# Adapter-routed per-sequence matrix product with residual, sorted into tiles

A Trainium2 kernel in raw Bass, and a series of changes to it. Each change is traced through the code, then its result is given.

DVE and PE sort the 128 sequences by adapter into 32 to 39 tiles of four sequences, and write tables of the sequence in each slot and the weight rank of each tile. SP loads most `x` tiles and ACT most of the weights; the identity is added to each weight, so that one product also gives the residual, and ACT and DVE split both operands into `hi` and `lo` parts. PE sums the `hi·hi`, `hi·lo` and `lo·hi` products of each tile in one of four PSUM banks, `out_ps`, and ACT copies the bank to one of eight `out_tile` buffers. Pool stores tiles 0 to 30 by indirect DMA, and SP and ACT store the four sequences of each later tile directly. Each engine runs its own program, ordered by hand-placed semaphores, and tiles from 32 on sit in `If` blocks on the tile count.

## The reference

~~~python
import numpy as np
import jax
import jax.numpy as jnp
def _softmax(x, axis=-1):
    return jax.nn.softmax(x, axis=axis)
def _gelu(x):
    return jax.nn.gelu(x, approximate=True)
def _silu(x):
    return jax.nn.silu(x)
def _sigmoid(x):
    return jax.nn.sigmoid(x)
def _layernorm(x, axis=-1, eps=1e-05):
    m = jnp.mean(x, axis=axis, keepdims=True)
    v = jnp.var(x, axis=axis, keepdims=True)
    return (x - m) / jnp.sqrt(v + eps)
def _scatter_add(tgt, idx, src, axis=0):
    return tgt.at[idx].add(src)
def _segment_sum(src, seg, n):
    return jax.ops.segment_sum(src, seg, n)
kernel_name = 'mk_cond_resid_d1_seqx_r8_a8d91d'
def setup_inputs(seed: int=0):
    np.random.seed(seed)
    _w = jnp.asarray
    def _rec_inputs():
        import jax
        import jax.numpy as jnp
        _rk = jax.random.key(seed)
        x = -0.000125 + 0.9999 * jax.random.normal(jax.random.fold_in(_rk, 1), (128, 32, 512), jnp.float32)
        _lenS = 32 - jax.random.randint(jax.random.fold_in(_rk, 7), (128,), 0, max(1, 32 // 4) + 1, jnp.int32)
        _lenS2 = 32 - jax.random.randint(jax.random.fold_in(_rk, 8), (128,), 0, max(1, 32 // 4) + 1, jnp.int32)
        itok_B_3_7 = jax.random.randint(jax.random.fold_in(_rk, 11), (128,), 3, 8, jnp.int32)
        return (x, itok_B_3_7)
    x, itok_B_3_7 = _rec_inputs()
    def _L0_cond_setup():
        import jax, jax.numpy as jnp
        import numpy as np
        MAX_LORAS, OUT, IN = (8, 512, 512)
        B, S = (4, 256)
        key = jax.random.key(seed)
        k1, k2, k3 = jax.random.split(key, 3)
        x = jax.random.normal(k1, (B, S, IN), dtype=jnp.float32)
        weight = jax.random.normal(k2, (MAX_LORAS, OUT, IN), dtype=jnp.float32) * 0.02
        adapter_ids = jax.random.randint(k3, (B,), 0, MAX_LORAS, dtype=jnp.int32)
        return {'x': x, 'weight': weight, 'adapter_ids': adapter_ids}
    _L0_cond_all = _L0_cond_setup()
    _L0_cond_in = {k: v for k, v in _L0_cond_all.items() if k in ('weight',)}
    del _L0_cond_all
    return {'x': x, 'itok_B_3_7': itok_B_3_7, 'L0_cond_weight': _L0_cond_in['weight']}
def reference(x, itok_B_3_7, L0_cond_weight):
    import jax
    import jax.numpy as jnp
    def _L0_cond_ref(x, weight, adapter_ids):
        import jax, jax.numpy as jnp
        import numpy as np
        MAX_LORAS, OUT, IN = (8, 512, 512)
        B, S = (4, 256)
        w = weight[adapter_ids]
        return jnp.einsum('bsi,boi->bso', x, w)
    x = x + _L0_cond_ref(x, L0_cond_weight, itok_B_3_7)
    return x
_drawn_inputs = setup_inputs
def setup_inputs(seed=0):
    import zlib
    import numpy as np
    out = dict(_drawn_inputs(seed))
    spreads = {}
    factors = {}
    for name, (base, spread) in spreads.items():
        noise = np.random.default_rng([zlib.crc32(name.encode()), seed]).standard_normal(out[name].shape)
        drawn = base * np.exp(spread * noise) if base else spread * noise
        out[name] = jnp.asarray(drawn.astype(out[name].dtype))
    for name, factor in factors.items():
        out[name] = (out[name] * factor).astype(out[name].dtype)
    return out
~~~

## The kernel

This version passes the check below.

~~~python
from contextlib import ExitStack
import numpy as np
import concourse.bass as bass
from concourse import mybir
from concourse.alu_op_type import AluOpType as ALU
B, S, D, ADAPTERS = 128, 32, 512, 8
P = 128
SEQS = P // S
MIN_TILES = B // SEQS
FIRST_TILES = 2
MAX_TILES = FIRST_TILES + (B + (ADAPTERS - 1) * (SEQS - 1)) // SEQS
SLOTS = SEQS * MAX_TILES
CHUNKS = D // P
W_PITCH = D + 64
X_BUFS = 10
XT_BUFS = 4
W_BUFS = 2
NEEDED_FROM = (0, 2, 7, 11, 15, 20, 24, 28)
OUT_BANKS = 4
OUT_BUFS = 8
LEAD = XT_BUFS
TAIL_FROM = 31
PAIR = 2
NEXT_SLOTS = 6 * SEQS
FIRST_ADAPTER = ADAPTERS - 1
FIRST_KEY = 2048
POOL_TILE = 3
WARM = 2 * P
WARM_UPS = (8, 1, 7, 3, 6)
FIRST_ORDER = (("hi", "hi", 0), ("hi", "lo", 0), ("hi", "hi", 1), ("hi", "lo", 1), ("hi", "hi", 2), ("lo", "hi", 0),
               ("lo", "hi", 1), ("lo", "hi", 2), ("hi", "lo", 2), ("hi", "hi", 3), ("lo", "hi", 3), ("hi", "lo", 3))
NO_ROW = B * S
TAIL_SLOTS = SLOTS - SEQS * TAIL_FROM
KEY = ADAPTERS
MAX_KEY = B * KEY + ADAPTERS - 1 + FIRST_KEY
IN_TABLE = "the table is written from slots that the program has counted itself, all below this bound"
def routed_adapter_kernel(nc, x_t, ids, w_t, out):
    f32, f32r, bf16, i32 = (mybir.dt.float32, mybir.dt.float32r, mybir.dt.bfloat16, mybir.dt.int32)
    COPY = mybir.ActivationFunctionType.Copy
    SP_ENGINE, ACT_ENGINE, POOL_ENGINE = mybir.EngineType.SP, mybir.EngineType.Activation, mybir.EngineType.Pool
    out_rows = out.rearrange("b s d -> (b s) d")
    ctx = ExitStack()
    with ctx:
        def sb(name, shape, dt):
            return ctx.enter_context(nc.sbuf_tensor(name, shape, dt))
        def ps(name, shape, dt):
            return ctx.enter_context(nc.psum_tensor(name, shape, dt))
        def sem(name):
            return ctx.enter_context(nc.semaphore(name))
        w_hi = sb("w_hi", [P, ADAPTERS, CHUNKS, D], f32r)
        w_lo = sb("w_lo", [P, ADAPTERS, CHUNKS, D], f32r)
        w_raw = [sb(f"w_raw{n}", [P, CHUNKS, D], f32) for n in range(W_BUFS)]
        x_raw = [sb(f"x_raw{n}", [P, SEQS, CHUNKS, S], f32) for n in range(X_BUFS)]
        xt_hi = [sb(f"xt_hi{n}", [P, CHUNKS, SEQS, S], f32r) for n in range(XT_BUFS)]
        xt_lo = [sb(f"xt_lo{n}", [P, CHUNKS, SEQS, S], f32r) for n in range(XT_BUFS)]
        out_tile = [sb(f"out_tile{n}", [P, D], f32) for n in range(OUT_BUFS)]
        row_of = sb("row_of", [P, MAX_TILES], i32)
        at_of = sb("at_of", [1, SLOTS], i32)
        spare = sb("spare", [1, TAIL_SLOTS], f32)
        seq_to = sb("seq_to", [1, TAIL_SLOTS], i32)
        rank_of_tile = sb("rank_of_tile", [1, MAX_TILES], i32)
        tile_count = sb("tile_count", [1, 1], i32)
        tail_count = sb("tail_count", [1, 1], i32)
        identity = sb("identity", [P, CHUNKS, P], f32)
        earlier = sb("earlier", [P, P], bf16)
        ones = nc.const_aps.tensor(1.0, [P, WARM], bf16)
        own_weight = sb("own_weight", [P, 2 * ADAPTERS], f32)
        adapter_no = sb("adapter_no", [P, 2 * ADAPTERS], f32)
        ids_row = sb("ids_row", [1, B], i32)
        from_end = sb("from_end", [1, B], f32)
        first_from_end = sb("first_from_end", [1, B], f32)
        first_at = sb("first_at", [1, FIRST_TILES * SEQS], i32)
        sum_base = sb("sum_base", [1, 2 * ADAPTERS], bf16)
        least_tiles = sb("least_tiles", [P, ADAPTERS], f32)
        place_no = sb("place_no", [P, SLOTS], f32)
        to_end = sb("to_end", [P, P], bf16)
        row_in_seq = sb("row_in_seq", [P, 1], i32)
        row_base = sb("row_base", [P, 1], f32)
        ids_bf = sb("ids_bf", [1, B], bf16)
        own = sb("own", [P, 2 * ADAPTERS], bf16)
        tiles_i = sb("tiles_i", [P, ADAPTERS], i32)
        sorted_key = sb("sorted_key", [1, ADAPTERS], i32)
        masked = sb("masked", [P, ADAPTERS], f32)
        own_key = sb("own_key", [P, 1], f32)
        own_rank = sb("own_rank", [P, 1], f32)
        own_rank_b = sb("own_rank_b", [P, 1], bf16)
        first_tile = sb("first_tile", [P, 1], f32)
        place = sb("place", [P, 1], f32)
        in_slot = sb("in_slot", [P, SLOTS], bf16)
        tiles_f = sb("tiles_f", [1, 1], f32)
        warm = sb("warm", [1, 1], f32)
        out_ps = [ps(f"out_ps{n}", [P, D], f32) for n in range(OUT_BANKS)]
        earlier_ps = ps("earlier_ps", [P, ADAPTERS + 1], f32)
        slot_ps = ps("slot_ps", [P, SLOTS], f32)
        rank_ps = ps("rank_ps", [1, MAX_TILES], f32)
        warm_ps = ps("warm_ps", [P, WARM], f32)
        count_ps = out_ps[OUT_BANKS - 1]
        sums, keys, counts = (count_ps[:, 0:2 * ADAPTERS], count_ps[:, 0:ADAPTERS], count_ps[:, ADAPTERS:2 * ADAPTERS])
        is_own = own[:, ADAPTERS:2 * ADAPTERS]
        ids_ps = earlier_ps[:, ADAPTERS:ADAPTERS + 1]
        ids_row_loaded = sem("ids_row_loaded")
        ids_cast = sem("ids_cast")
        ids_turned = sem("ids_turned")
        constants_ready = sem("constants_ready")
        identity_clean = sem("identity_clean")
        own_ready = sem("own_ready")
        first_found = sem("first_found")
        earlier_counted = sem("earlier_counted")
        counts_ready = sem("counts_ready")
        ranks_ready = sem("ranks_ready")
        slots_ready = sem("slots_ready")
        slots_summed = sem("slots_summed")
        seqs_ready = sem("seqs_ready")
        rows_ready = sem("rows_ready")
        tables_ready = sem("tables_ready")
        route_step = sem("route_step")
        x_loaded = [sem(f"x_loaded{n}") for n in range(X_BUFS)]
        pool_x_loaded = sem("pool_x_loaded")
        x0_rest_loaded = sem("x0_rest_loaded")
        w0_loaded = [sem(f"w0_loaded{c}") for c in range(CHUNKS)]
        w1_loaded = [sem(f"w1_loaded{c}") for c in range(CHUNKS)]
        w_loaded = [sem(f"w_loaded{n}") for n in range(W_BUFS)]
        x0_half_ready = sem("x0_half_ready")
        x_hi_ready = sem("x_hi_ready")
        x_lo_ready = sem("x_lo_ready")
        w0_plus_one = sem("w0_plus_one")
        w_plus_one = sem("w_plus_one")
        w_hi_ready = sem("w_hi_ready")
        w_lo_ready = sem("w_lo_ready")
        product_ready = sem("product_ready")
        out_copied = sem("out_copied")
        stored = [sem(f"stored{n}") for n in range(OUT_BUFS)]
        tail_stored = sem("tail_stored")
        all_stored = sem("all_stored")
        CONSTANTS = {"from_end": 1, "adapter_no": 2, "own_weight": 4, "earlier": 7, "sum_base": 8, "to_end": 9, "place_no": 10,
                     "least_tiles": 12, "row_in_seq": 13, "identity": 14}
        def load_rank_0(eng, chunks):
            for c in chunks:
                eng.dma_start(w_raw[0][:, c, :], w_t[FIRST_ADAPTER, c, :, 0:D]).then_inc(w0_loaded[c], 16)
        def wait_w_loaded(eng, rank, c):
            if rank == 0:
                eng.wait_ge(w0_loaded[c], 16)
            elif rank == 1:
                eng.wait_ge(w1_loaded[c], 16)
            else:
                eng.wait_ge(w_loaded[rank % W_BUFS], 16 * (rank // W_BUFS))
        def weight_steps(t):
            if t == NEEDED_FROM[1] - 1:
                return [(1, c) for c in range(CHUNKS)]
            return [(j, c) for j in range(2, ADAPTERS) for c in range(CHUNKS) if t == NEEDED_FROM[j] - 2 + c // 2]
        def weight_loads(t):
            return [j for j in range(2, ADAPTERS) if t == NEEDED_FROM[j] - 5]
        def add_one(eng, j, chunks):
            diagonal = w_raw[j % W_BUFS][:, :, :].rearrange("p c (k o) -> p (c k) o", o=P)[
                :, chunks.start * (CHUNKS + 1):(chunks.stop - 1) * (CHUNKS + 1) + 1:CHUNKS + 1, :]
            return eng.tensor_tensor(diagonal, diagonal, identity[:, chunks, :], ALU.add)
        def values_of(engine, table, columns, highest):
            _, values = nc.values_load_multi_w_load_instructions(
                table[0:1, columns], engines=[engine], min_val=0, max_val=highest,
                skip_runtime_bounds_check_because=IN_TABLE)
            return values
        def load_x(eng, n, m, b, loaded=None):
            eng.dma_start(x_raw[n][:, m, :, :], x_t[bass.ds(b, 1), :, :, :].rearrange("b p c r -> (b p) c r")
                          ).then_inc(x_loaded[n] if loaded is None else loaded, 16)
        def store(eng, n, m, b):
            eng.dma_start(out[bass.ds(b, 1), :, :].rearrange("b s d -> (b s) d"),
                          out_tile[n][S * m:S * m + S, :]).then_inc(tail_stored, 16)
        def conditional(eng, t, tiles):
            return eng.If(tiles > t)
        block = ctx.enter_context(nc.Block())
        @block.sync
        def _(sp):
            sp.dma_start(ids_row[:, :], ids.rearrange("(o b) -> o b", o=1)).then_inc(ids_row_loaded, 16)
            load_rank_0(sp, (1, 3))
            def load_tile(t, values):
                n = t % X_BUFS
                if t >= X_BUFS:
                    sp.wait_ge(x_lo_ready, t - X_BUFS + 1)
                for m, b in enumerate(values):
                    load_x(sp, n, m, b)
            def load_pair(t):
                values = values_of(SP_ENGINE, at_of, slice(SEQS * t, SEQS * (t + PAIR)), B)
                for i in range(PAIR):
                    load_tile(t + i, values[SEQS * i:SEQS * i + SEQS])
            sp.wait_ge(first_found, 1)
            first = values_of(SP_ENGINE, first_at, slice(0, FIRST_TILES * SEQS), B)
            load_tile(0, first[0:2])
            load_tile(1, first[SEQS:2 * SEQS])
            sp.wait_ge(seqs_ready, 1)
            load_tile(2, values_of(SP_ENGINE, at_of, slice(2 * SEQS, 3 * SEQS), B))
            load_pair(4)
            sp.wait_ge(seqs_ready, 2)
            for t in range(NEXT_SLOTS // SEQS, MIN_TILES, PAIR):
                load_pair(t)
            sp.wait_ge(tables_ready, 2)
            tiles = sp.value_load(tile_count[0:1, 0:1], min_val=MIN_TILES, max_val=MAX_TILES)
            for t in range(MIN_TILES, MAX_TILES):
                with conditional(sp, t, tiles):
                    load_tile(t, values_of(SP_ENGINE, at_of, slice(SEQS * t, SEQS * t + SEQS), B))
            tail = values_of(SP_ENGINE, seq_to, slice(0, TAIL_SLOTS // 2), B + TAIL_SLOTS - 1)
            def store_tile(t):
                sp.wait_ge(out_copied, t + 1)
                for m in range(2):
                    store(sp, t % OUT_BUFS, m, tail[2 * (t - TAIL_FROM) + m])
            for t in range(TAIL_FROM, MIN_TILES):
                store_tile(t)
            for t in range(MIN_TILES, MAX_TILES):
                with conditional(sp, t, tiles):
                    store_tile(t)
            tail_tiles = sp.value_load(tail_count[0:1, 0:1], min_val=MIN_TILES - TAIL_FROM, max_val=MAX_TILES - TAIL_FROM)
            sp.wait_ge(tail_stored, tail_tiles * (16 * SEQS))
            sp.sem_inc(all_stored, 1)
        @block.gpsimd
        def _(pool):
            def iota(out_, pattern, base, per_partition):
                nc.gpsimd.iota(out_, pattern, base=base, channel_multiplier=per_partition,
                               allow_small_or_imprecise_dtypes=True).then_inc(constants_ready, 1)
            iota(from_end[:, :], [[-1, B]], B, 0)
            iota(adapter_no[:, :], [[0, 2], [1, ADAPTERS]], 0, 0)
            nc.gpsimd.memset(own_weight[:, 0:ADAPTERS], float(KEY)).then_inc(constants_ready, 1)
            nc.gpsimd.memset(own_weight[:, ADAPTERS:2 * ADAPTERS], 1.0).then_inc(constants_ready, 1)
            iota(sum_base[:, 0:ADAPTERS], [[1, ADAPTERS]], 0, 0)
            nc.gpsimd.memset(sum_base[:, ADAPTERS:2 * ADAPTERS], 1.5).then_inc(constants_ready, 1)
            nc.gpsimd.affine_select(out=earlier[:, :], in_=ones[:, 0:P], compare_op=ALU.is_ge, fill=0.0,
                                    base=-1, pattern=[[1, P]], channel_multiplier=-1).then_inc(constants_ready, 1)
            pool.wait_ge(constants_ready, CONSTANTS["earlier"])
            nc.gpsimd.memset(sum_base[:, FIRST_ADAPTER:FIRST_ADAPTER + 1], float(FIRST_KEY)).then_inc(constants_ready, 1)
            iota(to_end[:, :], [[0, P]], B, -1)
            iota(place_no[:, :], [[1, SLOTS]], 0, 0)
            nc.gpsimd.memset(least_tiles[:, :], 0.0).then_inc(constants_ready, 1)
            pool.wait_ge(constants_ready, CONSTANTS["least_tiles"] - 1)
            nc.gpsimd.memset(least_tiles[:, FIRST_ADAPTER:FIRST_ADAPTER + 1], float(FIRST_TILES)).then_inc(constants_ready, 1)
            nc.gpsimd.iota(row_in_seq[:, :], [[0, 1]], base=0, channel_multiplier=1).then_inc(constants_ready, 1)
            nc.gpsimd.memset(identity[:, :, :], 0.0).then_inc(identity_clean, 1)
            pool.wait_ge(identity_clean, 1)
            nc.gpsimd.affine_select(out=identity[:, :, :], in_=identity[:, :, :], compare_op=ALU.not_equal, fill=1.0,
                                    base=0, pattern=[[0, CHUNKS], [-1, P]], channel_multiplier=1).then_inc(constants_ready, 1)
            pool.wait_ge(constants_ready, CONSTANTS["identity"])
            for c in range(CHUNKS):
                wait_w_loaded(pool, 0, c)
                add_one(nc.gpsimd, 0, slice(c, c + 1)).then_inc(w0_plus_one, 1)
            pool.wait_ge(seqs_ready, 1)
            for m, b in enumerate(values_of(POOL_ENGINE, at_of, slice(POOL_TILE * SEQS, (POOL_TILE + 1) * SEQS), B)):
                load_x(pool, POOL_TILE, m, b, pool_x_loaded)
            pool.wait_ge(rows_ready, 1)
            for t in range(TAIL_FROM):
                n = t % OUT_BUFS
                pool.wait_ge(out_copied, t + 1)
                nc.gpsimd.indirect_dma_start(
                    out=out_rows, out_offset=bass.IndirectOffsetOnAxis(ap=row_of[:, t:t + 1], axis=0),
                    in_=out_tile[n][:, :], in_offset=None,
                    bounds_check=NO_ROW - 1, oob_is_err=False).then_inc(stored[n], 16)
            for n in range(OUT_BUFS):
                pool.wait_ge(stored[n], 16 * ((TAIL_FROM - 1 - n) // OUT_BUFS + 1))
        @block.scalar
        def _(act):
            nc.scalar.activation(warm[:, :], ones[0:1, 0:1], COPY)
            load_rank_0(act, (0, 2))
            act.wait_ge(first_found, 1)
            for m, b in enumerate(values_of(ACT_ENGINE, first_at, slice(2, SEQS), B)):
                load_x(act, 0, m + 2, b, x0_rest_loaded)
            def load_rank_1(a, c):
                act.dma_start(w_raw[1][:, c, :], w_t[bass.ds(a, 1), c, :, 0:D].rearrange("a p o -> (a p) o")
                              ).then_inc(w1_loaded[c], 16)
            def load_rank(j):
                n = j % W_BUFS
                k = act.value_load(sorted_key[0:1, j:j + 1], min_val=0, max_val=MAX_KEY)
                act.wait_ge(w_lo_ready, (j - W_BUFS) * CHUNKS + CHUNKS)
                act.dma_start(w_raw[n][:, :, :], w_t[bass.ds(k & (KEY - 1), 1), :, :, 0:D].rearrange("a c p o -> p (a c) o"),
                              cond=k >= KEY, max_dma_last_dim=4 * D).then_inc(w_loaded[n], 16)
            def x_hi_part(t, chunks, seqs=slice(0, SEQS)):
                return nc.scalar.activation(xt_hi[t % XT_BUFS][:, chunks, seqs, :],
                                            x_raw[t % X_BUFS][:, seqs, chunks, :].rearrange("p m c r -> p c m r"), COPY)
            def split_x0():
                ours, others = slice(2, SEQS), slice(0, 2)
                act.wait_ge(x0_rest_loaded, 32)
                x_hi_part(0, slice(0, CHUNKS), ours)
                act.wait_ge(x_loaded[0], 32)
                x_hi_part(0, slice(0, CHUNKS // 2), others).then_inc(x0_half_ready, 1)
                x_hi_part(0, slice(CHUNKS // 2, CHUNKS), others).then_inc(x_hi_ready, 1)
            def split_x(t):
                if t == POOL_TILE:
                    act.wait_ge(pool_x_loaded, 16 * SEQS)
                else:
                    elsewhere = {0: 2, POOL_TILE: SEQS}.get(t % X_BUFS, 0)
                    act.wait_ge(x_loaded[t % X_BUFS], 16 * (SEQS * (t // X_BUFS + 1) - elsewhere))
                if t >= XT_BUFS:
                    act.wait_ge(product_ready, t - XT_BUFS + 1)
                x_hi_part(t, slice(0, CHUNKS)).then_inc(x_hi_ready, 1)
            def split_weight(j, c):
                if j == 0:
                    act.wait_ge(w0_plus_one, c + 1)
                else:
                    act.wait_ge(w_plus_one, c + 1 if j == 1 else CHUNKS + j - 1)
                nc.scalar.activation(w_hi[:, j, c, :], w_raw[j % W_BUFS][:, c, :], COPY).then_inc(w_hi_ready, 1)
            def copy_out(t):
                n = t % OUT_BUFS
                act.wait_ge(product_ready, t + 1)
                if t >= OUT_BUFS:
                    act.wait_ge(stored[n], 16 * (t // OUT_BUFS))
                nc.scalar.activation(out_tile[n][:, :], out_ps[t % OUT_BANKS][:, :], COPY).then_inc(out_copied, 1)
            def copy_out_and_store(t):
                copy_out(t)
                act.wait_ge(out_copied, t + 1)
                for m in range(2):
                    store(act, t % OUT_BUFS, m + 2, tail[2 * (t - TAIL_FROM) + m])
            split_weight(0, 0)
            split_weight(0, 1)
            split_x0()
            split_weight(0, 2)
            split_weight(0, 3)
            split_x(1)
            act.wait_ge(ranks_ready, 1)
            second = act.value_load(sorted_key[0:1, 1:2], min_val=0, max_val=MAX_KEY) & (KEY - 1)
            load_rank_1(second, 0)
            split_x(2)
            load_rank_1(second, 1)
            load_rank_1(second, 2)
            split_x(3)
            load_rank_1(second, 3)
            for t in range(MIN_TILES - LEAD):
                copy_out(t)
                split_x(t + LEAD)
                for j, c in weight_steps(t):
                    split_weight(j, c)
                for j in weight_loads(t):
                    load_rank(j)
            act.wait_ge(tables_ready, 2)
            tiles = act.value_load(tile_count[0:1, 0:1], min_val=MIN_TILES, max_val=MAX_TILES)
            tail = values_of(ACT_ENGINE, seq_to, slice(TAIL_SLOTS // 2, TAIL_SLOTS), B + TAIL_SLOTS - 1)
            for t in range(MIN_TILES - LEAD, MAX_TILES):
                if t < TAIL_FROM:
                    copy_out(t)
                elif t < MIN_TILES:
                    copy_out_and_store(t)
                else:
                    with conditional(act, t, tiles):
                        copy_out_and_store(t)
                if t + LEAD < MAX_TILES:
                    with conditional(act, t + LEAD, tiles):
                        split_x(t + LEAD)
        @block.vector
        def _(dve):
            steps = [0]
            def link(ins):
                steps[0] += 1
                ins.then_inc(route_step, 1)
                dve.wait_ge(route_step, steps[0])
            first, rest = slice(FIRST_TILES * SEQS, NEXT_SLOTS), slice(NEXT_SLOTS, SLOTS)
            dve.wait_ge(constants_ready, CONSTANTS["from_end"])
            dve.wait_ge(ids_row_loaded, 16)
            nc.vector.scalar_tensor_tensor(out=first_from_end[:, :], in0=ids_row[:, :], scalar=float(FIRST_ADAPTER),
                                           in1=from_end[:, :], op0=ALU.is_equal, op1=ALU.mult).then_inc(route_step, 1)
            nc.vector.tensor_copy(ids_bf[:, :], ids_row[:, :]).then_inc(ids_cast, 1)
            steps[0] += 1
            dve.wait_ge(route_step, steps[0])
            nc.vector.max(first_at[:, :], first_from_end[:, :]).then_inc(first_found, 1)
            dve.wait_ge(constants_ready, CONSTANTS["own_weight"])
            dve.wait_ge(ids_turned, 1)
            nc.vector.scalar_tensor_tensor(out=own[:, :], in0=adapter_no[:, :], scalar=ids_ps, in1=own_weight[:, :],
                                           op0=ALU.is_equal, op1=ALU.mult).then_inc(own_ready, 1)
            dve.wait_ge(counts_ready, 1)
            nc.vector.tensor_tensor_reduce(out=masked[:, :], in0=keys, in1=is_own, scale=1.0,
                                           scalar=0.0, op0=ALU.mult, op1=ALU.add, accum_out=own_key[:, 0:1]
                                           ).then_inc(route_step, 1)
            dve.wait_ge(constants_ready, CONSTANTS["least_tiles"])
            nc.vector.scalar_tensor_tensor(out=tiles_i[:, :], in0=counts, scalar=1.0 / SEQS, in1=least_tiles[:, :],
                                           op0=ALU.mult, op1=ALU.max).then_inc(route_step, 1)
            steps[0] += 2
            dve.wait_ge(route_step, steps[0])
            nc.vector.scalar_tensor_tensor(out=masked[:, :], in0=keys, scalar=own_key[:, 0:1], in1=tiles_i[:, :],
                                           op0=ALU.is_gt, op1=ALU.mult, accum_out=first_tile[:, 0:1]
                                           ).then_inc(route_step, 1)
            steps[0] += 1
            dve.wait_ge(route_step, steps[0])
            dve.wait_ge(earlier_counted, 1)
            link(nc.vector.tensor_tensor_reduce(out=masked[:, :], in0=earlier_ps[:, 0:ADAPTERS], in1=is_own,
                                                scale=1.0 / SEQS, scalar=first_tile[:, 0:1], op0=ALU.mult, op1=ALU.add,
                                                accum_out=place[:, 0:1]))
            nc.vector.tensor_scalar(in_slot[:, :], place_no[:, :], 1.0 / SEQS, place[:, 0:1], ALU.mult, ALU.is_equal
                                    ).then_inc(slots_ready, 1)
            link(nc.vector.tensor_scalar(masked[:, :], keys, own_key[:, 0:1], None, ALU.is_gt))
            link(nc.vector.tensor_reduce(out=own_rank[:, :], in_=masked[:, :], axis=mybir.AxisListType.X, op=ALU.add))
            nc.vector.tensor_copy(own_rank_b[:, :], own_rank[:, :]).then_inc(slots_ready, 1)
            dve.wait_ge(slots_summed, 1)
            nc.vector.tensor_copy(at_of[0:1, first], slot_ps[0:1, first]).then_inc(seqs_ready, 1)
            def split_weight(j, c):
                dve.wait_ge(w_hi_ready, j * CHUNKS + c + 1)
                nc.vector.tensor_tensor(w_lo[:, j, c, :], w_raw[j % W_BUFS][:, c, :], w_hi[:, j, c, :].bitcast(f32),
                                        ALU.subtract).then_inc(w_lo_ready, 1)
            def split_x(t):
                dve.wait_ge(x_hi_ready, t + 1)
                nc.vector.tensor_tensor(xt_lo[t % XT_BUFS][:, :, :, :],
                                        x_raw[t % X_BUFS][:, :, :, :].rearrange("p m c r -> p c m r"),
                                        xt_hi[t % XT_BUFS][:, :, :, :].bitcast(f32), ALU.subtract).then_inc(x_lo_ready, 1)
            split_weight(0, 0)
            split_weight(0, 1)
            split_x(0)
            split_weight(0, 2)
            split_weight(0, 3)
            nc.vector.max(sorted_key[0:1, :], keys[0:1, :]).then_inc(ranks_ready, 1)
            nc.vector.tensor_copy(at_of[0:1, rest], slot_ps[0:1, rest]).then_inc(seqs_ready, 1)
            dve.wait_ge(slots_summed, 2)
            nc.vector.tensor_copy(rank_of_tile[0:1, :], rank_ps[:, :]).then_inc(tables_ready, 1)
            split_x(1)
            link(nc.vector.tensor_scalar(row_in_seq[:, :], row_in_seq[:, :], S - 1, None, ALU.bitwise_and))
            link(nc.vector.tensor_scalar(row_base[:, :], row_in_seq[:, :], float(NO_ROW), None, ALU.add))
            by_place = slot_ps[:, :].rearrange("p (t m) -> p m t", m=SEQS)
            for m in range(SEQS):
                rows = slice(S * m, S * m + S)
                last = nc.vector.tensor_scalar(row_of[rows, :], by_place[rows, m, :], -float(S),
                                               row_base[rows, 0:1], ALU.mult, ALU.add)
            last.then_inc(rows_ready, 1)
            split_x(2)
            tail = slice(SLOTS - TAIL_SLOTS, SLOTS)
            link(nc.vector.scalar_tensor_tensor(out=spare[0:1, :], in0=slot_ps[0:1, tail], scalar=0.0,
                                                in1=place_no[0:1, 0:TAIL_SLOTS], op0=ALU.is_equal, op1=ALU.mult))
            link(nc.vector.tensor_scalar(spare[0:1, :], spare[0:1, :], float(B), None, ALU.add))
            by_half = seq_to[0:1, :].rearrange("o (h t m) -> o t h m", h=2, m=SEQS // 2)
            link(nc.vector.tensor_tensor(by_half, spare[0:1, :].rearrange("o (t h m) -> o t h m", h=2, m=SEQS // 2),
                                         slot_ps[0:1, tail].rearrange("o (t h m) -> o t h m", h=2, m=SEQS // 2), ALU.subtract))
            link(nc.vector.tensor_reduce(out=tiles_f[0:1, :], in_=tiles_i[0:1, :], axis=mybir.AxisListType.X, op=ALU.add))
            link(nc.vector.tensor_scalar(tail_count[0:1, :], tiles_f[0:1, :], -float(TAIL_FROM), None, ALU.add))
            nc.vector.tensor_copy(tile_count[0:1, :], tiles_f[0:1, :]).then_inc(tables_ready, 1)
            split_x(3)
            for t in range(MIN_TILES - LEAD):
                split_x(t + LEAD)
                for j, c in weight_steps(t):
                    if j == 1 and c == 0:
                        for k in range(CHUNKS):
                            wait_w_loaded(dve, j, k)
                            add_one(nc.vector, j, slice(k, k + 1)).then_inc(w_plus_one, 1)
                    elif c == 0:
                        wait_w_loaded(dve, j, c)
                        add_one(nc.vector, j, slice(0, CHUNKS)).then_inc(w_plus_one, 1)
                    split_weight(j, c)
            dve.wait_ge(tables_ready, 2)
            tiles = dve.value_load(tile_count[0:1, 0:1], min_val=MIN_TILES, max_val=MAX_TILES)
            for t in range(MIN_TILES, MAX_TILES):
                with conditional(dve, t, tiles):
                    split_x(t)
        @block.tensor
        def _(pe):
            def keep_warm(count):
                for _ in range(count):
                    nc.tensor.matmul(warm_ps[:, :], ones[:, 0:P], ones[:, :], start=True, stop=True)
            keep_warm(WARM_UPS[0])
            pe.wait_ge(ids_cast, 1)
            nc.tensor.matmul(ids_ps, ids_bf[:, :], ones[0:1, 0:1], start=True, stop=True).then_inc(ids_turned, 1)
            pe.wait_ge(constants_ready, CONSTANTS["to_end"])
            nc.tensor.matmul(sums, ones[0:1, 0:P], sum_base[:, :], start=True, stop=False)
            keep_warm(WARM_UPS[1])
            pe.wait_ge(own_ready, 1)
            nc.tensor.matmul(sums, ones[:, 0:P], own[:, :], start=False, stop=True).then_inc(counts_ready, 1)
            nc.tensor.matmul(earlier_ps[:, 0:ADAPTERS], earlier[:, :], is_own, start=True, stop=True).then_inc(earlier_counted, 1)
            keep_warm(WARM_UPS[2])
            pe.wait_ge(slots_ready, 1)
            nc.tensor.matmul(slot_ps[:, :], to_end[:, :], in_slot[:, :], start=True, stop=True).then_inc(slots_summed, 1)
            keep_warm(WARM_UPS[3])
            pe.wait_ge(slots_ready, 2)
            nc.tensor.matmul(rank_ps[:, :], own_rank_b[:, :], in_slot[:, :].rearrange("b (t m) -> b m t", m=SEQS)[:, 0, :],
                             start=True, stop=True).then_inc(slots_summed, 1)
            keep_warm(WARM_UPS[4])
            def multiply(t, rank):
                n, k = t % OUT_BANKS, t % XT_BUFS
                lefts, rights = {"hi": xt_hi, "lo": xt_lo}, {"hi": w_hi, "lo": w_lo}
                def product(left, right, c, start, stop):
                    return nc.tensor.matmul(out_ps[n][:, :], lefts[left][k][:, c, :, :].rearrange("p m r -> p (m r)"),
                                            rights[right][:, bass.ds(rank, 1), c, :].rearrange("p a o -> p (a o)"),
                                            start=start, stop=stop)
                if t == 0:
                    for i, (left, right, c) in enumerate(FIRST_ORDER):
                        if right == "lo":
                            pe.wait_ge(w_lo_ready, c + 1)
                        elif left == "hi":
                            pe.wait_ge(w_hi_ready, c + 1)
                            if c == 0:
                                pe.wait_ge(x0_half_ready, 1)
                            elif c == CHUNKS // 2:
                                pe.wait_ge(x_hi_ready, 1)
                        elif c == 0:
                            pe.wait_ge(x_lo_ready, 1)
                        last = product(left, right, c, i == 0, i == len(FIRST_ORDER) - 1)
                    last.then_inc(product_ready, 1)
                    return
                if t >= OUT_BANKS:
                    pe.wait_ge(out_copied, t - OUT_BANKS + 1)
                elif t == OUT_BANKS - 1:
                    pe.wait_ge(ranks_ready, 1)
                pe.wait_ge(w_lo_ready, rank * CHUNKS + CHUNKS)
                pe.wait_ge(x_hi_ready, t + 1)
                for c in range(CHUNKS):
                    product("hi", "hi", c, c == 0, False)
                    product("hi", "lo", c, False, False)
                pe.wait_ge(x_lo_ready, t + 1)
                for c in range(CHUNKS):
                    last = product("lo", "hi", c, False, c == CHUNKS - 1)
                last.then_inc(product_ready, 1)
            def rank_of(t):
                return pe.value_load(rank_of_tile[0:1, t:t + 1], min_val=0, max_val=ADAPTERS - 1)
            multiply(0, 0)
            for t in range(1, FIRST_TILES):
                multiply(t, 0)
            pe.wait_ge(tables_ready, 1)
            for t in range(FIRST_TILES, MIN_TILES):
                multiply(t, rank_of(t))
            pe.wait_ge(tables_ready, 2)
            tiles = pe.value_load(tile_count[0:1, 0:1], min_val=MIN_TILES, max_val=MAX_TILES)
            for t in range(MIN_TILES, MAX_TILES):
                with conditional(pe, t, tiles):
                    multiply(t, rank_of(t))
def kernel(**inputs):
    import concourse.bacc as bacc
    from concourse.bass_utils import run_bass_kernel_spmd
    x = np.asarray(inputs["x"])
    weight = np.asarray(inputs["L0_cond_weight"])
    x_t = np.zeros((B + 1, P, CHUNKS, S), x.dtype)
    x_t[1:] = x.reshape(B, S, CHUNKS, P).transpose(0, 3, 2, 1)[::-1]
    w_t = np.zeros((ADAPTERS, CHUNKS, P, W_PITCH), weight.dtype)
    w_t[:, :, :, :D] = weight.reshape(ADAPTERS, D, CHUNKS, P).transpose(0, 2, 3, 1)
    arrays = {"in_x": x_t, "in_ids": np.ascontiguousarray(inputs["itok_B_3_7"]), "in_weight": w_t}
    nc = bacc.Bacc("TRN2", target_bir_lowering=False, num_devices=1)
    args = [nc.dram_tensor(name, a.shape, mybir.dt.from_np(a.dtype), kind="ExternalInput").ap()
            for name, a in arrays.items()]
    out = nc.dram_tensor("out", (B + TAIL_SLOTS, S, D), mybir.dt.float32, kind="ExternalOutput").ap()
    routed_adapter_kernel(nc, *args, out)
    result = run_bass_kernel_spmd(nc, [arrays], core_ids=[0])
    return np.asarray(result.results[0]["out"])[:B]
~~~

## The check

Each version is built for the chip and then run in the instruction-level simulator with its race detector on. The run must end, and the outputs must be finite and agree with the reference within bounds. A version can fail by a data race (a PSUM bank conflict among them), a semaphore race, a deadlock, NaN or inf, wrong values, a read of memory that it has not written, or a refusal by the build. The simulator fills memory that was never written with NaN and refuses most reads of bytes that still belong to an earlier tile.

## Change 1, to the kernel above

~~~diff
--- before.py
+++ after.py
@@ -116,7 +116,6 @@
         route_step = sem("route_step")
         x_loaded = [sem(f"x_loaded{n}") for n in range(X_BUFS)]
         pool_x_loaded = sem("pool_x_loaded")
-        x0_rest_loaded = sem("x0_rest_loaded")
         w0_loaded = [sem(f"w0_loaded{c}") for c in range(CHUNKS)]
         w1_loaded = [sem(f"w1_loaded{c}") for c in range(CHUNKS)]
         w_loaded = [sem(f"w_loaded{n}") for n in range(W_BUFS)]
@@ -258,7 +257,7 @@
             load_rank_0(act, (0, 2))
             act.wait_ge(first_found, 1)
             for m, b in enumerate(values_of(ACT_ENGINE, first_at, slice(2, SEQS), B)):
-                load_x(act, 0, m + 2, b, x0_rest_loaded)
+                load_x(act, 0, m + 2, b)
             def load_rank_1(a, c):
                 act.dma_start(w_raw[1][:, c, :], w_t[bass.ds(a, 1), c, :, 0:D].rearrange("a p o -> (a p) o")
                               ).then_inc(w1_loaded[c], 16)
@@ -268,25 +267,22 @@
                 act.wait_ge(w_lo_ready, (j - W_BUFS) * CHUNKS + CHUNKS)
                 act.dma_start(w_raw[n][:, :, :], w_t[bass.ds(k & (KEY - 1), 1), :, :, 0:D].rearrange("a c p o -> p (a c) o"),
                               cond=k >= KEY, max_dma_last_dim=4 * D).then_inc(w_loaded[n], 16)
-            def x_hi_part(t, chunks, seqs=slice(0, SEQS)):
-                return nc.scalar.activation(xt_hi[t % XT_BUFS][:, chunks, seqs, :],
-                                            x_raw[t % X_BUFS][:, seqs, chunks, :].rearrange("p m c r -> p c m r"), COPY)
-            def split_x0():
-                ours, others = slice(2, SEQS), slice(0, 2)
-                act.wait_ge(x0_rest_loaded, 32)
-                x_hi_part(0, slice(0, CHUNKS), ours)
-                act.wait_ge(x_loaded[0], 32)
-                x_hi_part(0, slice(0, CHUNKS // 2), others).then_inc(x0_half_ready, 1)
-                x_hi_part(0, slice(CHUNKS // 2, CHUNKS), others).then_inc(x_hi_ready, 1)
+            def x_hi_part(t, chunks):
+                return nc.scalar.activation(xt_hi[t % XT_BUFS][:, chunks, :, :],
+                                            x_raw[t % X_BUFS][:, :, chunks, :].rearrange("p m c r -> p c m r"), COPY)
             def split_x(t):
                 if t == POOL_TILE:
                     act.wait_ge(pool_x_loaded, 16 * SEQS)
                 else:
-                    elsewhere = {0: 2, POOL_TILE: SEQS}.get(t % X_BUFS, 0)
-                    act.wait_ge(x_loaded[t % X_BUFS], 16 * (SEQS * (t // X_BUFS + 1) - elsewhere))
+                    by_pool = t % X_BUFS == POOL_TILE
+                    act.wait_ge(x_loaded[t % X_BUFS], 16 * SEQS * (t // X_BUFS + (not by_pool)))
                 if t >= XT_BUFS:
                     act.wait_ge(product_ready, t - XT_BUFS + 1)
-                x_hi_part(t, slice(0, CHUNKS)).then_inc(x_hi_ready, 1)
+                if t == 0:
+                    x_hi_part(t, slice(0, CHUNKS // 2)).then_inc(x0_half_ready, 1)
+                    x_hi_part(t, slice(CHUNKS // 2, CHUNKS)).then_inc(x_hi_ready, 1)
+                else:
+                    x_hi_part(t, slice(0, CHUNKS)).then_inc(x_hi_ready, 1)
             def split_weight(j, c):
                 if j == 0:
                     act.wait_ge(w0_plus_one, c + 1)
@@ -306,7 +302,7 @@
                     store(act, t % OUT_BUFS, m + 2, tail[2 * (t - TAIL_FROM) + m])
             split_weight(0, 0)
             split_weight(0, 1)
-            split_x0()
+            split_x(0)
             split_weight(0, 2)
             split_weight(0, 3)
             split_x(1)
~~~

The change drops `x0_rest_loaded`, counts all four loads of tile 0 on `x_loaded[0]`, and converts tile 0 in two chunk halves through `split_x`. Two things are to be checked: whether the wait on `x_loaded[0]` covers the loads from both SP and ACT, and whether the new threshold in `split_x` matches the increments of each `x_loaded` semaphore, that of slot `POOL_TILE` included.

SP issues `load_tile(0, first[0:2])`, two loads into parts 0 and 1 of `x_raw[0]`, and ACT issues two into parts 2 and 3. All four now add 16 to `x_loaded[0]`, 64 in total, and for tile 0 the wait asks for 16 * 4 * 1 = 64. SP's next load into this slot is tile 10, behind `x_lo_ready` at 1, which follows ACT's conversion of tile 0, so nothing else can fill the count. The Trainium skill ("DMA: Bandwidth & Descriptors") says that only the full count means all data landed; 64 is the full count of both queues.

Slot 0 then gains 64 per tile, and tiles 10, 20 and 30 wait for 128, 192 and 256. Pool loads tile 3 on `pool_x_loaded` and SP skips it, so `x_loaded[3]` first counts tile 13: `by_pool` gives 64 there, then 128 and 192. Every other slot has 64 per load round. Each threshold equals the sum issued so far.

The halves of tile 0 still increment `x0_half_ready` and `x_hi_ready`, on which PE waits before chunks 0 and 2.

Verdict: it passes the check.

Result: the version passed the check.

## Change 2, on top of change 1

~~~diff
--- before.py
+++ after.py
@@ -21,6 +21,7 @@
 LEAD = XT_BUFS
 TAIL_FROM = 31
 PAIR = 2
+HALF_LAG = 2
 NEXT_SLOTS = 6 * SEQS
 FIRST_ADAPTER = ADAPTERS - 1
 FIRST_KEY = 2048
@@ -128,6 +129,7 @@
         w_lo_ready = sem("w_lo_ready")
         product_ready = sem("product_ready")
         out_copied = sem("out_copied")
+        tail_half_copied = sem("tail_half_copied")
         stored = [sem(f"stored{n}") for n in range(OUT_BUFS)]
         tail_stored = sem("tail_stored")
         all_stored = sem("all_stored")
@@ -197,8 +199,11 @@
                 with conditional(sp, t, tiles):
                     load_tile(t, values_of(SP_ENGINE, at_of, slice(SEQS * t, SEQS * t + SEQS), B))
             tail = values_of(SP_ENGINE, seq_to, slice(0, TAIL_SLOTS // 2), B + TAIL_SLOTS - 1)
+            tail_tiles = sp.value_load(tail_count[0:1, 0:1], min_val=MIN_TILES - TAIL_FROM, max_val=MAX_TILES - TAIL_FROM)
+            tail_landings = sp.snap(tail_tiles * (16 * SEQS))
             def store_tile(t):
                 sp.wait_ge(out_copied, t + 1)
+                sp.wait_ge(tail_half_copied, t - TAIL_FROM + 1)
                 for m in range(2):
                     store(sp, t % OUT_BUFS, m, tail[2 * (t - TAIL_FROM) + m])
             for t in range(TAIL_FROM, MIN_TILES):
@@ -206,8 +211,7 @@
             for t in range(MIN_TILES, MAX_TILES):
                 with conditional(sp, t, tiles):
                     store_tile(t)
-            tail_tiles = sp.value_load(tail_count[0:1, 0:1], min_val=MIN_TILES - TAIL_FROM, max_val=MAX_TILES - TAIL_FROM)
-            sp.wait_ge(tail_stored, tail_tiles * (16 * SEQS))
+            sp.wait_ge(tail_stored, tail_landings)
             sp.sem_inc(all_stored, 1)
         @block.gpsimd
         def _(pool):
@@ -294,10 +298,12 @@
                 act.wait_ge(product_ready, t + 1)
                 if t >= OUT_BUFS:
                     act.wait_ge(stored[n], 16 * (t // OUT_BUFS))
-                nc.scalar.activation(out_tile[n][:, :], out_ps[t % OUT_BANKS][:, :], COPY).then_inc(out_copied, 1)
+                mine = slice(0, D if t < TAIL_FROM else D // 2)
+                nc.scalar.activation(out_tile[n][:, mine], out_ps[t % OUT_BANKS][:, mine], COPY).then_inc(out_copied, 1)
             def copy_out_and_store(t):
                 copy_out(t)
                 act.wait_ge(out_copied, t + 1)
+                act.wait_ge(tail_half_copied, t - TAIL_FROM + 1)
                 for m in range(2):
                     store(act, t % OUT_BUFS, m + 2, tail[2 * (t - TAIL_FROM) + m])
             split_weight(0, 0)
@@ -432,9 +438,21 @@
                     split_weight(j, c)
             dve.wait_ge(tables_ready, 2)
             tiles = dve.value_load(tile_count[0:1, 0:1], min_val=MIN_TILES, max_val=MAX_TILES)
-            for t in range(MIN_TILES, MAX_TILES):
-                with conditional(dve, t, tiles):
-                    split_x(t)
+            def copy_half(t):
+                n = t % OUT_BUFS
+                dve.wait_ge(product_ready, t + 1)
+                dve.wait_ge(stored[n], 16 * (t // OUT_BUFS))
+                nc.vector.tensor_copy(out_tile[n][:, D // 2:D], out_ps[t % OUT_BANKS][:, D // 2:D]).then_inc(tail_half_copied, 1)
+            for t in range(TAIL_FROM, MAX_TILES + HALF_LAG):
+                if MIN_TILES <= t < MAX_TILES:
+                    with conditional(dve, t, tiles):
+                        split_x(t)
+                late = t - HALF_LAG
+                if TAIL_FROM <= late < MIN_TILES:
+                    copy_half(late)
+                elif MIN_TILES <= late:
+                    with conditional(dve, late, tiles):
+                        copy_half(late)
         @block.tensor
         def _(pe):
             def keep_warm(count):
@@ -481,6 +499,8 @@
                     return
                 if t >= OUT_BANKS:
                     pe.wait_ge(out_copied, t - OUT_BANKS + 1)
+                    if t - OUT_BANKS >= TAIL_FROM:
+                        pe.wait_ge(tail_half_copied, t - OUT_BANKS - TAIL_FROM + 1)
                 elif t == OUT_BANKS - 1:
                     pe.wait_ge(ranks_ready, 1)
                 pe.wait_ge(w_lo_ready, rank * CHUNKS + CHUNKS)
~~~

From tile `TAIL_FROM` on, ACT copies the first half of the columns, DVE's `copy_half` copies the rest `HALF_LAG` steps late, and SP snaps its final count earlier. Two things are to be checked: whether the engines' program orders let every wait on `tail_half_copied` be met, and whether each store of `out_tile` and each reuse of an `out_ps` bank follows both half copies.

DVE runs `split_x(t)` and then `copy_half(t - HALF_LAG)`, so `copy_half(31)` follows `split_x(33)`, which needs ACT's `split_x(33)`. ACT issues that in its step of tile 29 and first waits on `tail_half_copied` in the step of tile 31. In general `copy_half(t)` needs ACT up to `split_x(t + 2)`, and ACT has issued `split_x(t + 3)` before its wait, so every count is reached.

Both storing engines wait for `out_copied` at `t + 1` and `tail_half_copied` at `t - 30`. PE waits for both counts of tile `t - OUT_BANKS`. Stores and reuse hold.

The two copies themselves remain. For tile 31 both read `out_ps[3]`, 512 fp32 per partition, which is one 2 KiB bank. Each waits for `product_ready` at 32 and `stored[7]` at 48. ACT waits for `tail_half_copied` only after its read, and `copy_half` never waits for `out_copied`. The Trainium skill ("PSUM — Partial Sum Buffer") forbids two engines on one bank and quadrant at once, reads of disjoint columns included. The two reads race on the bank.

Verdict: it fails with a data race.

Result: the version failed with a data race.

~~~text
PsumBankConflict: PSUM bank conflict (core 0): DVE READ(out_ps3) and the earlier Activation READ(out_ps3) both use PSUM bank 3, partitions 0-31, and nothing orders them: the earlier instruction is Activation instruction #114 and engine DVE is only synchronized with Activation instructions through #112. Two engines may not access one 2048-byte PSUM bank within the same 32-partition quadrant at the same time, reads included and whether or not their bytes overlap (here partitions 0-127 on Activation and 0-127 on DVE): the bank is one single-ported RAM per partition and the hardware does not arbitrate. On trn2 the NEFF runs to completion and NRT reports TRAINIUM_NC_ERROR_TYPE_PSUM_COLLISION (NRT_EXEC_COMPLETED_WITH_ERR, code 1004), a colliding read can return corrupted data and a colliding Activation or DVE write is mostly dropped; measured for every pairing of a PE write, an Activation read or write and a DVE read or write in one block, clean across quadrants and across banks. Order the two with a semaphore wait, or put them on different banks. (neuron-cc's scheduler fences such pairs, in a pass concourse does not run; Tile serializes the accesses to each PSUM bank.)
[cut]
~~~

## Change 3, on top of change 1

~~~diff
--- before.py
+++ after.py
@@ -294,7 +294,8 @@
                 act.wait_ge(product_ready, t + 1)
                 if t >= OUT_BUFS:
                     act.wait_ge(stored[n], 16 * (t // OUT_BUFS))
-                nc.scalar.activation(out_tile[n][:, :], out_ps[t % OUT_BANKS][:, :], COPY).then_inc(out_copied, 1)
+                mine = slice(0, D if t < TAIL_FROM else D // 2)
+                nc.scalar.activation(out_tile[n][:, mine], out_ps[t % OUT_BANKS][:, mine], COPY).then_inc(out_copied, 1)
             def copy_out_and_store(t):
                 copy_out(t)
                 act.wait_ge(out_copied, t + 1)
~~~

The change makes ACT's `copy_out` copy all `D` columns for tiles below `TAIL_FROM` and the first `D // 2` columns for later tiles. Two things are to be checked: whether columns `D // 2` to `D` of `out_tile` hold the tile's own product when the tail stores read them, and whether `out_copied` still marks a complete tile for the indirect stores below `TAIL_FROM`.

For `t >= TAIL_FROM`, `mine` is `slice(0, 256)`, so ACT writes columns 0 to 255 of `out_tile[t % OUT_BUFS]`, and no other engine writes that buffer. The tail stores read `out_tile[n][S * m:S * m + S, :]`, all 512 columns. Tile 31 uses slot 7, last written in full by tile 23; tiles 32 to 38 use slots 0 to 6, last written in full by tiles 24 to 30. Columns 256 to 511 thus hold the product of the tile eight earlier, which belongs to other sequences.

For `t < 31`, `mine` is `slice(0, D)`. Each of the first 31 counts of `out_copied` marks 512 copied columns, and Pool's `pool.wait_ge(out_copied, t + 1)` guards a complete tile. The indirect stores hold.

The tail is never empty: 31 tiles of 4 slots take at most 124 of the 128 sequences, so at least four lie in tile 31 or later. For each of them, 32 rows by 256 columns go out with values of the tile eight earlier. They are finite and properly ordered by semaphores, but wrong.

Verdict: it gives wrong values.

Result: the version gave wrong values.

~~~text
output 0 (128, 32, 512): relative error 2.620e-01 (under 2e-2 is asked for); farthest at (98, 13, 414): -2.3583180904388428 for 3.8635315895080566
~~~
